# Signalling of gather arrival order and ring-slot release in the GNN kernel, with the plan values and waits that count them

A Trainium2 kernel in raw Bass, reviewed for correctness before it was run.

## The reference

~~~python
import numpy as np
import jax
import jax.numpy as jnp
def _softmax(x, axis=-1):
    return jax.nn.softmax(x, axis=axis)
def _gelu(x):
    return jax.nn.gelu(x, approximate=True)
def _silu(x):
    return jax.nn.silu(x)
def _sigmoid(x):
    return jax.nn.sigmoid(x)
def _layernorm(x, axis=-1, eps=1e-05):
    m = jnp.mean(x, axis=axis, keepdims=True)
    v = jnp.var(x, axis=axis, keepdims=True)
    return (x - m) / jnp.sqrt(v + eps)
def _scatter_add(tgt, idx, src, axis=0):
    return tgt.at[idx].add(src)
def _segment_sum(src, seg, n):
    return jax.ops.segment_sum(src, seg, n)
kernel_name = 'mk_gnn_preln_d2_gnn_r16_5e939a'
def setup_inputs(seed: int=0):
    np.random.seed(seed)
    _w = jnp.asarray
    def _rec_inputs():
        import jax
        import jax.numpy as jnp
        _gk = jax.random.key(seed)
        x = -0.0003713 + 1 * jax.random.normal(jax.random.fold_in(_gk, 1), (6250, 256), jnp.float32)
        _s = jax.random.randint(jax.random.fold_in(_gk, 2), (50000,), 0, 6250, jnp.int32)
        _d = jax.random.randint(jax.random.fold_in(_gk, 3), (50000,), 0, 6250, jnp.int32)
        _loop = jnp.arange(6250, dtype=jnp.int32)
        src = jnp.concatenate([_s, _d, _loop])
        dst = jnp.concatenate([_d, _s, _loop])
        _o = jnp.argsort(dst, stable=True)
        src = src[_o]
        dst = dst[_o]
        edge_type_8 = jax.random.randint(jax.random.fold_in(_gk, 13), (106250,), 0, 8, jnp.int32)
        return (x, src, dst, edge_type_8)
    x, src, dst, edge_type_8 = _rec_inputs()
    def _L0_gnn_setup():
        import jax, jax.numpy as jnp
        import numpy as np
        N, E, D, R, L = (3125, 15625, 256, 8, 3)
        key = jax.random.key(seed)
        k = jax.random.split(key, 7)
        scale = 1.0 / np.sqrt(D)
        x = jax.random.normal(k[0], (N, D), dtype=jnp.float32)
        edge_index = jax.random.randint(k[1], (2, E), 0, N, dtype=jnp.int64)
        edge_type = jax.random.randint(k[2], (E,), 0, R, dtype=jnp.int64)
        W_rel = jax.random.normal(k[3], (L, R, D, D), dtype=jnp.float32) * scale
        W_root = jax.random.normal(k[4], (L, D, D), dtype=jnp.float32) * scale
        bias = jax.random.normal(k[5], (L, D), dtype=jnp.float32) * 0.02
        return {'x': x, 'edge_index': edge_index, 'edge_type': edge_type, 'W_rel': W_rel, 'W_root': W_root, 'bias': bias}
    _L0_gnn_all = _L0_gnn_setup()
    _L0_gnn_in = {k: v for k, v in _L0_gnn_all.items() if k in ('W_rel', 'W_root', 'bias')}
    del _L0_gnn_all
    def _L1_gnn_setup():
        import jax, jax.numpy as jnp
        import numpy as np
        N_NODES = 6250
        N_EDGES = 200000
        IN_F = 256
        OUT_F = 256
        NEG_SLOPE = 0.2
        key = jax.random.key(seed)
        ks = jax.random.split(key, 8)
        x = jax.random.normal(ks[0], (N_NODES, IN_F), dtype=jnp.float32)
        Wv = jax.random.normal(ks[1], (IN_F, OUT_F), dtype=jnp.float32) / np.sqrt(IN_F)
        bv = jnp.zeros((OUT_F,), dtype=jnp.float32)
        wq = jax.random.normal(ks[2], (OUT_F,), dtype=jnp.float32) / np.sqrt(OUT_F)
        bq = jnp.zeros((), dtype=jnp.float32)
        wk = jax.random.normal(ks[3], (OUT_F,), dtype=jnp.float32) / np.sqrt(OUT_F)
        bk = jnp.zeros((), dtype=jnp.float32)
        src = jax.random.randint(ks[4], (N_EDGES,), 0, N_NODES, dtype=jnp.int32)
        dst = jax.random.randint(ks[5], (N_EDGES,), 0, N_NODES, dtype=jnp.int32)
        return {'x': x, 'Wv': Wv, 'bv': bv, 'wq': wq, 'bq': bq, 'wk': wk, 'bk': bk, 'src': src, 'dst': dst}
    _L1_gnn_all = _L1_gnn_setup()
    _L1_gnn_in = {k: v for k, v in _L1_gnn_all.items() if k in ('Wv', 'bv', 'wq', 'bq', 'wk', 'bk')}
    del _L1_gnn_all
    return {'x': x, 'src': src, 'dst': dst, 'edge_type_8': edge_type_8, 'L0_gnn_W_rel': _L0_gnn_in['W_rel'], 'L0_gnn_W_root': _L0_gnn_in['W_root'], 'L0_gnn_bias': _L0_gnn_in['bias'], 'L1_gnn_Wv': _L1_gnn_in['Wv'], 'L1_gnn_bv': _L1_gnn_in['bv'], 'L1_gnn_wq': _L1_gnn_in['wq'], 'L1_gnn_bq': _L1_gnn_in['bq'], 'L1_gnn_wk': _L1_gnn_in['wk'], 'L1_gnn_bk': _L1_gnn_in['bk']}
def reference(x, src, dst, edge_type_8, L0_gnn_W_rel, L0_gnn_W_root, L0_gnn_bias, L1_gnn_Wv, L1_gnn_bv, L1_gnn_wq, L1_gnn_bq, L1_gnn_wk, L1_gnn_bk):
    import jax
    import jax.numpy as jnp
    def _L0_gnn_ref(x, edge_index, edge_type, W_rel, W_root, bias):
        import jax, jax.numpy as jnp
        import numpy as np
        N, E, D, R, L = (3125, 15625, 256, 8, 3)
        src, dst = (edge_index[0], edge_index[1])
        n_layers = W_rel.shape[0]
        for l in range(n_layers):
            xr = jnp.einsum('nd,rde->rne', x, W_rel[l])
            msg = xr[edge_type, src]
            agg = jax.ops.segment_sum(msg, dst, num_segments=x.shape[0])
            x = jax.nn.relu(agg + x @ W_root[l] + bias[l])
        return x
    def _L1_gnn_ref(x, Wv, bv, wq, bq, wk, bk, src, dst):
        import jax, jax.numpy as jnp
        import numpy as np
        N_NODES = 6250
        N_EDGES = 200000
        IN_F = 256
        OUT_F = 256
        NEG_SLOPE = 0.2
        n = x.shape[0]
        h = x @ Wv + bv
        q = h @ wq + bq
        k = h @ wk + bk
        e = q[src] + k[dst]
        c = jnp.where(e > 0, e, NEG_SLOPE * e)
        m = jax.ops.segment_max(c, dst, num_segments=n)
        ex = jnp.exp(c - m[dst])
        s = jax.ops.segment_sum(ex, dst, num_segments=n)
        attn = ex / s[dst]
        msg = h[src] * attn[:, None]
        out = jax.ops.segment_sum(msg, dst, num_segments=n)
        return out
    edge_index = jnp.stack([src, dst])
    h = jnp.maximum(_layernorm(x, axis=-1), 0.0)
    x = x + _L0_gnn_ref(h, edge_index, edge_type_8, L0_gnn_W_rel, L0_gnn_W_root, L0_gnn_bias)
    h = jnp.maximum(_layernorm(x, axis=-1), 0.0)
    x = x + _L1_gnn_ref(h, L1_gnn_Wv, L1_gnn_bv, L1_gnn_wq, L1_gnn_bq, L1_gnn_wk, L1_gnn_bk, src, dst)
    return x
_drawn_inputs = setup_inputs
def setup_inputs(seed=0):
    import zlib
    import numpy as np
    out = dict(_drawn_inputs(seed))
    spreads = {'L1_gnn_bv': (0.0, 0.8)}
    factors = {'L0_gnn_bias': 8.0, 'L1_gnn_Wv': 4.965, 'L1_gnn_wq': 8.0, 'L1_gnn_wk': 8.0}
    for name, (base, spread) in spreads.items():
        noise = np.random.default_rng([zlib.crc32(name.encode()), seed]).standard_normal(out[name].shape)
        drawn = base * np.exp(spread * noise) if base else spread * noise
        out[name] = jnp.asarray(drawn.astype(out[name].dtype))
    for name, factor in factors.items():
        out[name] = (out[name] * factor).astype(out[name].dtype)
    return out
~~~

## The kernel before

This version passed the check below.

Parts that the change does not touch are left out, as marked.

~~~python
import numpy as np
import concourse.bass as bass
from concourse import mybir
from contextlib import ExitStack
F32 = mybir.dt.float32
I32 = mybir.dt.int32
ALU = mybir.AluOpType
ACT = mybir.ActivationFunctionType
AX = mybir.AxisListType
P = 128
EPS = 1e-5
SLOPE = 0.2
FAR = 1e30
LEAST_MAX = -1e29
def gnn_program(nc, x, src, dst, etype, w_rel, w_root, bias, wv, bv, wq, bq, wk, bk, out):
    N, D = x.shape
    E = src.shape[0]
    L, R = w_rel.shape[0], w_rel.shape[1]
    K = D // P
    NT = (N + P - 1) // P
    LAST = N - (NT - 1) * P
    PAIRS = NT // 2
    assert NT % 2 == 1 and D == K * P and R % 2 == 0
    USES = [PAIRS + 1, PAIRS]
    TROWS = NT * P * R
    HROW = D + 4
    TW = R * D
    RUN = -(-E // (16 * P)) * 16
    RUNS, RUN_TAIL = E // RUN, E % RUN
    LOOPS = -(-(N // P + 5) // 8) * 8
    KEPT = -(-(RUN - N // P + 4) // 4) * 4
    COUNT_BITS, PLACE_BITS, CODE_BITS = LOOPS.bit_length(), 8, 16
    PLACE_AT, CODE_AT = COUNT_BITS, COUNT_BITS + PLACE_BITS
    assert 0 < RUNS < P and LOOPS <= RUN and KEPT <= RUN and TROWS <= 1 << CODE_BITS and CODE_AT + CODE_BITS < 31
    NCH = -(-(RUNS * KEPT + min(RUN_TAIL, KEPT)) // P)
    KM = -(-NCH // P)
    COLS = KM * P
    FIRST_BLOCKS = (KM + 1) // 2
    GROUP = 4
    CH = NCH
    GROUPS = -(-CH // GROUP)
    RINGS = 10
    RING = GROUP * RINGS
    MEAN = -(-(E - N) * P // N)
    SLOTS = -(-(MEAN + P) // P) + 1
    HELD = SLOTS + 1
    PIECES = -(-HELD // GROUP)
    LAG = 8
    PART_ENDS = (1, PIECES - 1)
    PARTS = len(PART_ENDS)
    SECOND_PART = (PART_ENDS[0] + 1) * GROUP
    AT_ONCE = 7
    RELEASES = GROUPS - RINGS
    HALF = -(-GROUPS // 2)
    STEP = min(SLOTS, (CH - SLOTS) // NT)
    FARB = -(-RUN // HELD)
    FAR_EDGES = FARB * HELD * P
    FAR_PAD = FAR_EDGES // P - RUN
    PLAN = -(-(SLOTS + PIECES) // 8) * 8
    BATCH = 16
    PARTED = 1
    assert SLOTS <= CH and HELD + 2 * GROUP <= RING and HALF <= P and CH <= COLS and 0 < FAR_PAD and FIRST_BLOCKS <= KM
    assert PIECES == -(-SLOTS // GROUP)
    assert (2 * SLOTS - 1 - SECOND_PART + GROUP - 1) // GROUP <= LAG < RINGS and PIECES >= 3
    assert 1 < KM and FIRST_BLOCKS * P <= 512
    PAD_DST = 1e6
    RINGS_PAST = CH // RING
    def slots_of(c, end=HELD):
        return range(GROUP * c, min(GROUP * (c + 1), end))
    def gathered(c):
        return slots_of(c, SLOTS)
    def chunks_of(n):
        return range(GROUP * n, min(GROUP * (n + 1), CH))
    def gathers_to(l, n):
        of_ring = range(n % RINGS, GROUPS, RINGS)
        return sum(len(chunks_of(g)) * (l + (g <= n)) for g in of_ring)
    tables = [nc.dram_tensor(f"table{l}", (TROWS, D), F32, kind="Internal").ap() for l in range(L)]
    tables_by_node = [t.rearrange("(n r) d -> n (r d)", r=R) for t in tables]
    h_table = nc.dram_tensor("h_table", (NT * P, HROW), F32, kind="Internal").ap()
    features = nc.dram_tensor("features", (NT * P, K * P), F32, kind="Internal").ap()
    need_dram = nc.dram_tensor("need_dram", (2 * HALF,), I32, kind="Internal").ap()
    kept_code = nc.dram_tensor("kept_code", (P * KEPT,), F32, kind="Internal").ap()
    kept_dst = nc.dram_tensor("kept_dst", (P * KEPT,), F32, kind="Internal").ap()
    far_lists = [nc.dram_tensor(f"far_{name}_list", (FAR_EDGES,), I32, kind="Internal").ap() for name in ("code", "src", "dst")]
    ctx = ExitStack()
    with ctx:
        def sb(name, shape, dt=F32):
            return ctx.enter_context(nc.sbuf_tensor(name, shape, dt))
        def sem(name):
            return ctx.enter_context(nc.semaphore(name))
        def sems(name, n):
            return [sem(f"{name}{k}") for k in range(n)]
        WIDTH = HELD * P
        root = sb("root", [P, NT, D])
# ... lines 95 to 97 left out
        stage = sb("stage", [P, 2, TW])
        code = sb("code", [P, COLS], I32)
        dst_T = sb("dst_T", [P, COLS])
        local = sb("local", [P, NT + 1, HELD])
# ... lines 102 to 104 left out
        loop_code = sb("loop_code", [P, LOOPS])
        loop_index, loop_part = sb("loop_index", [P, LOOPS], I32), sb("loop_part", [P, LOOPS], I32)
        loop_node, loop_base, loop_kind = (sb(name, [P, LOOPS]) for name in ("loop_node", "loop_base", "loop_kind"))
        node_masks = sb("node_masks", [P, 2, GROUP, P])
        tile_kinds = sb("tile_kinds", [P, 2, GROUP, NT])
        sound = sb("sound", [P, 1])
        z = sb("z", [P, 2, D])
# ... lines 112 to 138 left out
        tile_base = sb("tile_base", [P, NT + 1])
        starts = sb("starts", [1, NT], I32)
        plan = sb("plan", [1, NT * PLAN], I32)
        need = sb("need", [1, 2 * HALF], I32)
        extra_blocks = sb("extra_blocks", [1, 1], I32)
        far_index = sb("far_index", [P, HELD], I32)
        far_dst = sb("far_dst", [P, HELD], I32)
        far_local = sb("far_local", [P, HELD])
        weights = wide[:, 0:K * (R + 1) * D].rearrange("p (k w) -> p k w", k=K)
# ... lines 148 to 192 left out
        CREDIT = 1
        CONSTS = 10
        sum_ps = [ctx.enter_context(nc.psum_tensor(f"sum_ps{b}", [P, 512], F32)) for b in range(2)]
        turn_ps = ctx.enter_context(nc.psum_tensor("turn_ps", [P, K, P], F32))
        NB = R // 2 + 1
        bank = [ctx.enter_context(nc.psum_tensor(f"bank{q}", [P, 512], F32)) for q in range(NB)]
# ... lines 199 to 216 left out
        broken_marked, broken_reduced, broken_summed, broken_copied = (
            sem("broken_marked"), sem("broken_reduced"), sem("broken_summed"), sem("broken_copied"))
        plan_marked, plan_reduced, need_reduced = sem("plan_marked"), sem("plan_reduced"), sem("need_reduced")
        need_kept, need_loaded = sem("need_kept"), sem("need_loaded")
        plan_ready = sem("plan_ready")
# ... lines 222 to 235 left out
        features_stored, features_loaded = sems("features_stored", 2), sems("features_loaded", 2)
        landed = sems("landed", RINGS)
        in_order = sem("in_order")
        added = sem("added")
        released = sem("released")
        mask_ready = sems("mask_ready", 2)
        mask_distance = sems("mask_distance", 2)
# ... lines 243 to 281 left out
        EDGE_LOADS = 8
        FAR_STORES = 6
        CHUNK_LOADS = 2 * (bool(KEPT // P) + bool(KEPT % P))
        code_i = desk[:, RUN * 3:RUN * 4].bitcast(I32)
        dst_kept = desk[:, 0:COLS]
        def columns(t, c):
            return t[:, GROUP * P * c:min(GROUP * P * (c + 1), WIDTH)]
        def tile_added(l, tile):
            return CREDIT + (l * NT + tile + 1) * PARTS
        def bank_of_table(l, q):
            return tables_by_node[l][(NT - 1) * P:NT * P, 512 * q:512 * (q + 1)]
        def table_stored(l, b, uses):
            return 16 * (CREDIT + uses + (l * (R // 2 - 1) if b == (NT - 1) % 2 else 0))
        AT_MOST_GROUPS = (1 << GROUPS.bit_length()) - 1
        AT_MOST_PARTS = (1 << (NT * PARTS).bit_length()) - 1
        def load_plan(eng, i):
            _, values = nc.values_load_multi_w_load_instructions(
                plan[0:1, bass.ds(i * PLAN, PLAN)], engines=[eng.engine], min_val=0, max_val=(RING - 1) * HROW,
                skip_runtime_bounds_check_because="ring offsets and group counts, clamped where they are computed")
            return values[0:SLOTS], [groups & AT_MOST_GROUPS for groups in values[SLOTS:SLOTS + PIECES]]
        loaded_extra = {}
        def load_extra_blocks(eng):
            eng.wait_ge(plan_ready, 1)
            loaded_extra[eng.engine] = eng.value_load(extra_blocks[0:1, 0:1], min_val=0, max_val=FARB)
        def extra(eng):
            return loaded_extra[eng.engine]
# ... lines 308 to 318 left out
        full_n = [HALF, 2, NT]
        plan_rows = plan[:, :].rearrange("p (t s) -> p t s", s=PLAN)
        SOME = min(9, NT // 2 | 1)
        LATER = (NT - SOME) // 2
        FIRST_CLOSING = 4 if PAIRS >= 20 else 1
        FIRST_STEP = 27 if PAIRS >= 20 else 2 * PAIRS
# ... lines 325 to 346 left out
        def _(pool):
# ... lines 348 to 392 left out
            for to, of, first in ((dst_i, dst, 0), (next_i, dst, 1), (src_i, src, 0), (type_i, etype, 0)):
                rest = E - first - RUNS * RUN
                pool.dma_start(to[0:RUNS, :], of[first:first + RUNS * RUN].rearrange("(p e) -> p e", e=RUN)
                               ).then_inc(edges_loaded, 16)
                pool.dma_start(to[RUNS:RUNS + 1, 0:rest], of[first + RUNS * RUN:E].unsqueeze(0)).then_inc(edges_loaded, 16)
            pool.wait_ge(edges_loaded, 16 * EDGE_LOADS)
            for k, (whole, pad) in enumerate(((None, pad_zero), (src_i, pad_zero), (dst_i, pad_dst))):
# ... lines 400 to 448 left out
            at_start = first_f[0:1, :]
            step(pool.tensor_tensor(passed, at_start.unsqueeze(2).to_broadcast([1, NT, RINGS_PAST]),
                                    ring_starts.unsqueeze(1).to_broadcast([1, NT, RINGS_PAST]), ALU.subtract))
            pool.tensor_scalar(passed, passed, 0.0, None, ALU.is_ge).then_inc(plan_marked, 1)
            by_piece = [1, NT, PIECES]
            step(pool.tensor_tensor(piece_ends, at_start.unsqueeze(2).to_broadcast(by_piece),
                                    piece_end.unsqueeze(1).to_broadcast(by_piece), ALU.add))
            pool.tensor_copy(piece_ends_i, piece_ends).then_inc(plan_marked, 1)
            step(pool.tensor_tensor(past, limit.unsqueeze(2).to_broadcast(full_n),
                                    first_f[0:HALF, :].unsqueeze(1).to_broadcast(full_n), ALU.subtract))
            step(pool.tensor_scalar(need_sum, past, 0.0, None, ALU.is_ge))
            step(pool.tensor_tensor(need_sum, need_sum, parts_to.unsqueeze(1).to_broadcast(full_n), ALU.mult))
            step(pool.tensor_scalar(past, past, float(SECOND_PART), None, ALU.is_ge))
            pool.tensor_tensor(need_sum, need_sum, past, ALU.add).then_inc(plan_marked, 1)
# ... lines 463 to 474 left out
            step(pool.tensor_tensor(local[:, 0:NT, 0:SLOTS], local[:, 0:NT, 0:SLOTS],
                                    tile_base[:, 0:NT].unsqueeze(2).to_broadcast([P, NT, SLOTS]), ALU.subtract))
            pool.wait_ge(plan_reduced, 2)
            by_slot = [1, NT, SLOTS]
            offsets = slot_at.rearrange("p (t s) -> p t s", s=SLOTS)
            rounded = wraps.rearrange("p (t s) -> p t s", s=SLOTS)
            step(pool.tensor_scalar(rounds, rounds, -float(RING), None, ALU.mult))
            step(pool.tensor_tensor(rounds, rounds, at_start, ALU.add))
            step(pool.tensor_tensor(offsets, rounds.unsqueeze(2).to_broadcast(by_slot),
                                    slot_number.unsqueeze(1).to_broadcast(by_slot), ALU.add))
            step(pool.tensor_scalar(rounded, offsets, float(RING), -float(RING), ALU.is_ge, ALU.mult))
            step(pool.tensor_tensor(offsets, offsets, rounded, ALU.add))
            step(pool.tensor_scalar(plan_rows[:, :, 0:SLOTS], offsets, float(HROW), None, ALU.mult))
            pool.wait_ge(need_reduced, 1)
            step(pool.tensor_copy(need_i, need_f))
            pool.dma_start(need_dram.rearrange("(r j) -> r j", j=2), need_i).then_inc(need_kept, 16)
            pool.wait_ge(need_kept, 16)
            pool.dma_start(need[0:1, :], need_dram.unsqueeze(0)).then_inc(need_loaded, 16)
            pool.wait_ge(need_loaded, 16)
            pool.wait_ge(code_ready, 2)
            pool.wait_ge(far_kept, 16 * FAR_STORES)
            pool.memset(credit[:, 95:96], 0.0).then_inc(plan_ready, 1)
            load_extra_blocks(pool)
            def gather_pass(l, table, width):
                if l:
                    pool.wait_ge(in_order, l * GROUPS)
                for n in range(GROUPS):
                    if n >= RINGS:
                        pool.wait_ge(released, l * RELEASES + n - RINGS + 1)
                    for c in chunks_of(n):
                        pool.indirect_dma_start(
                            slot(c % RING, width), None, table,
                            bass.IndirectOffsetOnAxis(ap=code[:, c:c + 1], axis=0)).then_inc(landed[n % RINGS], 16)
            def wait_tables(l):
                for b in range(2):
                    pool.wait_ge(stored[b], table_stored(l + 1, b, USES[b] * (l + 1)))
            def far_gather(k, number, listed, landed_here, indices, table, width):
                settle(pool, number + 1)
                pool.wait_ge(listed, number + 1)
                for to, of in ((far_index, indices), (far_dst, far_lists[2])):
                    pool.dma_start(to[:, :], of[bass.ds(k * (HELD * P), HELD * P)].rearrange("(s p) -> p s", p=P),
                                   allow_slow_non_contiguous=True).then_inc(far_dma, 16)
                pool.wait_ge(far_dma, 32)
                for s in range(HELD):
                    pool.indirect_dma_start(
                        slot(s, width), None, table,
                        bass.IndirectOffsetOnAxis(ap=far_index[:, s:s + 1], axis=0)).then_inc(far_dma, 16)
                pool.wait_ge(far_dma, 16 * (HELD + 2))
                pool.inc_swdge_sem([far_dma], [16 * (HELD + 2)], mode="sub")
                pool.sem_inc(landed_here, 1)
            nb = extra(pool)
            for l in range(L):
# ... lines 527 to 545 left out
        def _(sp):
            def load_first_weights(q):
                for k in range(K):
                    sp.dma_start(weights[:, k, 512 * q:512 * (q + 1)].rearrange("p (r e) -> p r e", e=D),
                                 w_rel[0, 512 // D * q:512 // D * (q + 1), k * P:(k + 1) * P, :].rearrange("r p e -> p r e")
                                 ).then_inc(first_weights[q], 16)
            def load_root_weights(l):
                for k in range(K):
                    to = weights[:, k, R * D:(R + 1) * D] if l else first_root[:, k, :]
                    sp.dma_start(to, w_root[l, k * P:(k + 1) * P, :]).then_inc(weights_loaded, 16)
                sp.dma_start(bias_row[:, :], bias[l:l + 1, :].to_broadcast([P, D])).then_inc(weights_loaded, 16)
            def load_weights(l):
                for k in range(K):
                    sp.dma_start(weights[:, k, 0:R * D].rearrange("p (r e) -> p r e", r=R),
                                 w_rel[l, :, k * P:(k + 1) * P, :].rearrange("r p e -> p r e")
                                 ).then_inc(weights_loaded, 16)
                load_root_weights(l)
            def store_table(i, use, b):
                for q in range(R // 2):
                    sp.wait_ge(evacuated[q], CREDIT + i + 1)
                sp.dma_start(tables_by_node[0][bass.ds(i * P, P), :], stage[:, b, :]).then_inc(stored[b], 16)
            def load_start(first, end, arrives):
                sp.dma_start(root[:, first:end, :], x[first * P:end * P, :].rearrange("(n p) d -> p n d", p=P)
                             ).then_inc(arrives, 16)
            def load_later(i, j, b, last=False):
                rows = LAST if last else P
                base = (NT - 1) * P if last else i * P
                sp.wait_ge(x_later[b], 16 * CREDIT + 16 * j)
                sp.dma_start(root[0:rows, i, :], x[bass.ds(base, rows), :]).then_inc(x_later[b], 16)
            load_start(0, 1, x_first)
            for q in range(2):
# ... lines 577 to 580 left out
            load_root_weights(0)
            sp.wait_ge(consts_ready, CONSTS)
            for row, of in ((bv_row, bv), (wq_row, wq), (wk_row, wk)):
                sp.dma_start(row[:, :], of.unsqueeze(0).to_broadcast([P, D])).then_inc(params_loaded, 16)
            for k, of in enumerate((bq, bk)):
                sp.dma_start(bqk[:, k:k + 1], of.unsqueeze(0).to_broadcast([P, 1])).then_inc(params_loaded, 16)
            def store_features(i, j, b):
                sp.wait_ge(xT_ready[b], j + 1)
                sp.dma_start(features[bass.ds(i * P, P), :], xT[:, b, :, :].rearrange("p k n -> p (k n)")
                             ).then_inc(features_stored[b], 16)
            def before_layers(i, j, b):
# ... lines 592 to 603 left out
            store_features(NT - 1, PAIRS, 0)
            for q in range(R // 2):
                sp.wait_ge(evacuated[q], CREDIT + NT)
                sp.dma_start(bank_of_table(0, q), stage[:, 0, 512 * q:512 * (q + 1)]).then_inc(stored[0], 16)
            for b in range(2):
                sp.wait_ge(features_stored[b], 16 * CREDIT + 16 * USES[b])
            sp.wait_ge(plan_ready, 1)
            sp.wait_ge(need_loaded, 16)
            def relay(l):
                counts = []
                for n in range(GROUPS):
                    sp.wait_ge(landed[n % RINGS], 16 * gathers_to(l, n))
                    sp.sem_inc(in_order, 1)
                    m = n - LAG
                    if 0 <= m < RELEASES:
                        if m % BATCH == 0:
                            end = min(m + BATCH, GROUPS)
                            _, counts = nc.values_load_multi_w_load_instructions(
                                need[0:1, m:end], engines=[sp.engine], min_val=1, max_val=NT * PARTS,
                                skip_runtime_bounds_check_because="counts of parts, largest over the tiles")
                        value = (counts[m % BATCH] & AT_MOST_PARTS) + (CREDIT + l * NT * PARTS)
                        settle(sp, value)
                        sp.wait_ge(added, value)
                        sp.sem_inc(released, 1)
            for l in range(L):
                for q in range(NB):
                    sp.wait_ge(evacuated[q], CREDIT + NT * (l + 1))
                for b in range(2):
                    sp.wait_ge(stored[b], table_stored(l + 1, b, USES[b] * (l + 1)))
                if l < L - 1:
                    load_weights(l + 1)
                else:
                    for k in range(K):
                        sp.dma_start(wv_sb[:, k, :], wv[k * P:(k + 1) * P, :]).then_inc(params_loaded, 16)
                relay(l)
            relay(L)
            for b in range(2):
                sp.wait_ge(out_stored[b], 16 * CREDIT + 16 * USES[b])
        @block.vector
        def _(dve):
            for k, counted_by_type in enumerate((root_step, back_step)):
                nc.vector.memset(credit[:, 92 + k:93 + k], 0.0).then_inc(counted_by_type, R)
            by_one = (*z_ready, *turned, *transformed, *h_ready, *evacuated, *h_biased, *scored, *out_ready,
                      *attn_ready, added, far_done, f_done, f_scored, f_attn)
            for k, counted_by_one in enumerate(by_one):
                nc.vector.memset(credit[:, k:k + 1], 0.0).then_inc(counted_by_one, CREDIT)
            by_dma = (*stored, *h_stored, *out_stored, *features_stored, *x_later)
            for k, counted_by_dma in enumerate(by_dma, len(by_one)):
                nc.vector.memset(credit[:, k:k + 1], 0.0).then_inc(counted_by_dma, 16 * CREDIT)
# ... lines 653 to 751 left out
            def join_words():
                dve.wait_ge(coded, 1)
                in_order_step(nc.vector.tensor_copy(words, loop_rest))
                in_order_step(nc.vector.tensor_tensor(moved, code_i, step_up, ALU.mult))
                in_order_step(nc.vector.tensor_scalar(moved, moved, CODE_AT, None, ALU.logical_shift_left))
            def list_loop_codes():
                in_order_step(nc.vector.tensor_tensor(words, words, moved, ALU.bitwise_or))
                in_order_step(nc.vector.scalar_tensor_tensor(loop_rest, code_i, 1.0, is_loop, ALU.add, ALU.mult))
            def find_movers(bit):
                in_order_step(nc.vector.tensor_scalar(moved, words, 31 - bit, 31, ALU.logical_shift_left,
                                                      ALU.arith_shift_right))
                in_order_step(nc.vector.tensor_tensor(moved, moved, words, ALU.bitwise_and))
            def move_up(bit):
# ... lines 765 to 785 left out
            def read_loops():
                in_order_step(nc.vector.tensor_scalar(loop_index[:, :], loop_code[:, :], -1.0, None, ALU.add))
                in_order_step(nc.vector.tensor_scalar(loop_part[:, :], loop_index[:, :], R.bit_length() - 1, P - 1,
                                                      ALU.arith_shift_right, ALU.bitwise_and))
                in_order_step(nc.vector.tensor_copy(loop_node[:, :], loop_part[:, :]))
                in_order_step(nc.vector.tensor_scalar(loop_part[:, :], loop_index[:, :], R.bit_length() - 1, -P,
                                                      ALU.arith_shift_right, ALU.bitwise_and))
                in_order_step(nc.vector.tensor_copy(loop_base[:, :], loop_part[:, :]))
                in_order_step(nc.vector.tensor_scalar(loop_part[:, :], loop_index[:, :], R - 1, None, ALU.bitwise_and))
# ... lines 795 to 806 left out
                nc.vector.tensor_reduce(count, other, AX.X, ALU.add).then_inc(counted, 1)
            def keep_code():
                dve.wait_ge(code_turned, 1)
                first = FIRST_BLOCKS * P
                nc.vector.tensor_copy(code[:, 0:first], sum_ps[0][:, 0:first]).then_inc(code_ready, 1)
                nc.vector.tensor_copy(code[:, first:COLS], sum_ps[1][:, 0:COLS - first]).then_inc(code_ready, 1)
            def any_broken():
                dve.wait_ge(broken_marked, 1)
                in_order_step(nc.vector.tensor_reduce(broken_p, meets.rearrange("p t m -> p (t m)"), AX.X, ALU.max))
                nc.vector.tensor_tensor(broken_p, broken_p, bad, ALU.max).then_inc(broken_reduced, 1)
            def plan_sums():
                dve.wait_ge(plan_marked, 3)
                nc.vector.tensor_scalar(plan_rows[:, :, SLOTS:SLOTS + PIECES], piece_ends_i, GROUP.bit_length() - 1, None,
                                        ALU.arith_shift_right).then_inc(plan_reduced, 1)
                nc.vector.tensor_reduce(rounds, passed, AX.X, ALU.add).then_inc(plan_reduced, 1)
                nc.vector.tensor_reduce(need_f, need_sum, AX.X, ALU.max).then_inc(need_reduced, 1)
            dve.wait_ge(x_first, 16)
            first_norm(0, 0, 0)
            dve.wait_ge(x_some, 16)
            closings = (find_loops, count_loops, make_words, measure_runs, join_words, list_loop_codes,
                        *(lambda bit=bit, step=step: step(bit) for bit in range(COUNT_BITS)
                          for step in (find_movers, move_up)), read_codes, read_places)
            takings = tuple(lambda k=k: take_loops(k) for k in range(LOOPS // 8))
            before_layers_at(tile_before_layers, (
                (SOME // 2 * 2, from_here_later), *((closing(k), step) for k, step in enumerate(closings)),
                (place(0), chunk_ranges), (place(1), keep_code),
# ... lines 833 to 835 left out
            for k in range(LOOPS):
                g, at_pair = divmod(k, GROUP)
                if at_pair == 0 and g >= 2:
                    dve.wait_ge(loops_added, g - 1)
                nc.vector.tensor_scalar(node_masks[:, g % 2, at_pair, :], node_row[:, :], loop_node[:, k:k + 1], None,
                                        ALU.is_equal).then_inc(node_masks_ready, 1)
                nc.vector.tensor_scalar(tile_kinds[:, g % 2, at_pair, :], tile_base[:, 0:NT], loop_base[:, k:k + 1],
                                        loop_kind[:, k:k + 1], ALU.is_equal, ALU.mult).then_inc(node_masks_ready, 1)
            dve.wait_ge(loops_added, LOOPS // GROUP)
            in_order_step(nc.vector.tensor_scalar(loop_type[:, :], bank[NB - 1][:, 0:NT], sound[:, 0:1], None, ALU.mult))
            for t in range(R):
# ... lines 847 to 857 left out
            def far_block(k, i, number, listed, landed_here, localised):
                dve.sem_inc(listed, 1)
                settle(dve, number + 1)
                dve.wait_ge(landed_here, number + 1)
# ... lines 862 to 865 left out
            def far_conv_block(number, k, i):
                far_block(k, i, number, far_listed, far_landed, far_localised)
                nc.vector.tensor_tensor(masks[:, 0, :, :], node_row[:, :].unsqueeze(1).to_broadcast(full),
                                        far_local[:, :].unsqueeze(2).to_broadcast(full), ALU.is_equal
                                        ).then_inc(far_mask, 1)
                dve.wait_ge(far_aggregated, number + 1)
# ... lines 872 to 908 left out
            def sum_and_normalise(i, j, b, last=False):
                settle(dve, tile_added(L - 1, i))
                dve.wait_ge(added, tile_added(L - 1, i))
                nc.vector.tensor_tensor(summed[:, :], sum_ps[b][:, 0:D], root[:, i, :], ALU.add
                                        ).then_inc(summed_ready, 1)
                dve.wait_ge(summed_ready, i + 1)
                dve.wait_ge(x_loaded[b], 16 * (j + 1))
                nc.vector.scalar_tensor_tensor(root[:, i, :], summed[:, :], 0.0, x_tile[:, b, :], ALU.max, ALU.add
                                               ).then_inc(residual_ready, 1)
                settle(dve, i + 1)
                dve.wait_ge(residual_ready, i + 1)
                statistics(root[:, i, :], NT + i)
                normalise(root[:, i, :], L * USES[b] + j, b)
                if last:
                    dve.wait_ge(in_order, L * GROUPS)
                    nc.vector.tensor_scalar(code[:, :], code[:, :], R.bit_length() - 1, None, ALU.arith_shift_right
                                            ).then_inc(code_shifted, 1)
            def to_attention(i, j, b):
                dve.wait_ge(h_ready[b], CREDIT + j + 1)
                dve.wait_ge(h_stored[b], 16 * CREDIT + 16 * j)
                nc.vector.tensor_tensor(h_row[:, b, 0:D], bank[b][:, 0:D], bv_row[:, :], ALU.add
                                        ).then_inc(h_biased[b], 1)
                dve.wait_ge(h_biased[b], CREDIT + j + 1)
                for k, (row, to) in enumerate(((wq_row, product), (wk_row, summed))):
                    last = nc.vector.scalar_tensor_tensor(to, h_row[:, b, 0:D], 1.0, row[:, :], ALU.mult, ALU.mult,
                                                          accum_out=denom[:, k:k + 1])
                last.then_inc(dot_ready, 1)
# ... lines 936 to 955 left out
            def far_attention_block(phase, k, i, number, passed):
                far_block(k, i, number, f_listed, f_landed, f_localised)
                nc.vector.tensor_tensor(masks[:, 0, :, :], node_row[:, :].unsqueeze(1).to_broadcast(full),
                                        far_local[:, :].unsqueeze(2).to_broadcast(full), ALU.not_equal
                                        ).then_inc(f_mask, 1)
                dve.wait_ge(f_mask, number + 1)
# ... lines 962 to 995 left out
                dve.wait_ge(f_aggregated, applied + 1)
                nc.vector.scalar_tensor_tensor(root[:, i, :], sum_ps[0][:, 0:D], denom[:, 2:3], root[:, i, :],
                                               ALU.mult, ALU.add).then_inc(f_done, 1)
                settle(dve, CREDIT + number + 1)
                dve.wait_ge(f_done, CREDIT + number + 1)
            for b in range(2):
                dve.wait_ge(turned[b], CREDIT + (L + 1) * USES[b])
            with dve.If(nb > 0):
                dve.wait_ge(code_shifted, 1)
                attention_phases(dve, far_attention_block)
            def lower_piece(where, j, b, c):
                slots, groups = where
                settle(dve, L * GROUPS + groups[c])
                dve.wait_ge(others_ready[b], PIECES * j + c + 1)
                dve.wait_ge(in_order, L * GROUPS + groups[c])
                if c == PIECES - 1:
                    dve.wait_ge(own_loaded[b], 16 * (j + 1))
                for s in slots_of(c):
                    source = ring[:, bass.ds(slots[s] + D, 1)] if s < SLOTS else own_rows[:, b, D:D + 1]
                    last = nc.vector.tensor_scalar(masks[:, b, s, :], masks[:, b, s, :], -FAR, source, ALU.mult, ALU.add)
                last.then_inc(masked[b], 1)
            def leaky_piece(i, b, c):
                settle(dve, PIECES * i + c + 1)
                dve.wait_ge(scaled, PIECES * i + c + 1)
                leaky(i, b, c).then_inc(scored[c], 1)
            def max_piece(i, b, c):
                settle(dve, CREDIT + i + 1)
# ... lines 1023 to 1054 left out
            MIDDLE = PIECES - 1
# ... lines 1056 to 1073 left out
        def _(act):
# ... lines 1075 to 1265 left out
            LATE = PIECES - 2
# ... lines 1267 to 1308 left out
        def _(pe):
# ... lines 1310 to 1334 left out
            AHEAD = list(range(NB - 2))
            REST = list(range(NB - 2, NB))
            FIRST_REST = REST[:-1]
# ... lines 1338 to 1364 left out
            transform(NT - 1, PAIRS, 0, AHEAD + FIRST_REST, first=True)
            for g in range(LOOPS // GROUP):
                pe.wait_ge(node_masks_ready, 2 * GROUP * (g + 1))
                for k in range(GROUP):
                    last = nc.tensor.matmul(bank[NB - 1][:, 0:NT], node_masks[:, g % 2, k, :], tile_kinds[:, g % 2, k, :],
                                            start=(g == k == 0), stop=(g == LOOPS // GROUP - 1 and k == GROUP - 1))
                last.then_inc(loops_added, 1)
            load_extra_blocks(pe)
# ... lines 1373 to 1384 left out
                    further(pe, lambda k, i: far_conv_block((l * nb + k) * NT + i))
            def at_offset(offset):
                return ring[:, bass.ds(offset, D)]
            def sum_tile(l, where, j, b, pieces=range(PIECES)):
                slots, groups = where
                use = l * USES[b] + j
                if l == 0 and pieces[0] == 0:
                    pe.wait_ge(features_loaded[b], 16 * (use + 1))
                    for k in range(K):
                        nc.tensor.matmul(sum_ps[b][:, 0:D], first_T[:, b, k, :], first_root[:, k, :],
                                         start=(k == 0), stop=False)
                for c in pieces:
                    settle(pe, l * GROUPS + groups[c])
                    pe.wait_ge(mask_ready[b], use + 1)
                    pe.wait_ge(in_order, l * GROUPS + groups[c])
                    for s in gathered(c):
                        last = nc.tensor.matmul(sum_ps[b][:, 0:D], masks[:, b, s, :], at_offset(slots[s]),
                                                start=(s == 0 and l > 0), stop=(s == SLOTS - 1))
                    if c in PART_ENDS:
                        last.then_inc(added, 1)
            def turn_sum(l, j, b):
                turn((l + 1) * USES[b] + j, b)
            def next_table(l, i, j, b, upcoming=None):
                if l == 0 and i < NT - 1:
                    settle(pe, loops_done(i + 1, R))
                    pe.wait_ge(back_step, loops_done(i + 1, R))
                return transform((l + 1) * NT + i, (l + 1) * USES[b] + j, b, AHEAD + REST,
# ... lines 1412 to 1463 left out
            def turn_scores(b, c):
                for s in slots_of(c):
                    last = nc.tensor.transpose(score_ps[c % 2][:, s % GROUP * P:(s % GROUP + 1) * P], masks[:, b, s, :],
                                               ident[:, :])
                return last
            def turn_back(b, c):
                for s in slots_of(c):
                    last = nc.tensor.transpose(attn_ps[c % 2][:, s % GROUP * P:(s % GROUP + 1) * P],
                                               scores[b][:, s * P:(s + 1) * P], ident[:, :])
                return last
# ... lines 1474 to 1502 left out
            LATEST = [max(c for c in range(PIECES) if c % 2 == parity) for parity in range(2)]
# ... lines 1504 to 1533 left out
_INS = ['x', 'src', 'dst', 'edge_type_8', 'L0_gnn_W_rel', 'L0_gnn_W_root', 'L0_gnn_bias', 'L1_gnn_Wv', 'L1_gnn_bv',
        'L1_gnn_wq', 'L1_gnn_bq', 'L1_gnn_wk', 'L1_gnn_bk']
def kernel(**inputs):
# ... lines 1537 to 1540 left out
    for name in _INS:
        a = np.ascontiguousarray(inputs[name])
        arrays[f"in_{name}_dram"] = a
        args.append(nc.dram_tensor(f"in_{name}_dram", a.shape, mybir.dt.from_np(a.dtype), kind="ExternalInput").ap())
    args.append(nc.dram_tensor("out_0_dram", inputs['x'].shape, F32, kind="ExternalOutput").ap())
# ... lines 1546 to 1549 left out
~~~

## The change

The sync engine relays gather completions to the other engines through `in_order`, and hands ring slots back to the gather queue through `released`. This version posts each of those signals as the completion of a small DMA into a marker tensor, `order_marks` or `release_marks`, instead of as a bare semaphore increment. A DMA completion counts 16, so the static waits, the piece counts in `plan` and their mask are scaled by 16. The sync engine waits for every marker at the end.

~~~diff
--- before.py
+++ after.py
@@ -78,8 +78,10 @@
     tables_by_node = [t.rearrange("(n r) d -> n (r d)", r=R) for t in tables]
     h_table = nc.dram_tensor("h_table", (NT * P, HROW), F32, kind="Internal").ap()
     features = nc.dram_tensor("features", (NT * P, K * P), F32, kind="Internal").ap()
     need_dram = nc.dram_tensor("need_dram", (2 * HALF,), I32, kind="Internal").ap()
+    order_marks = nc.dram_tensor("order_marks", (1, (L + 1) * GROUPS), I32, kind="Internal").ap()
+    release_marks = nc.dram_tensor("release_marks", (1, (L + 1) * RELEASES), I32, kind="Internal").ap()
     kept_code = nc.dram_tensor("kept_code", (P * KEPT,), F32, kind="Internal").ap()
     kept_dst = nc.dram_tensor("kept_dst", (P * KEPT,), F32, kind="Internal").ap()
     far_lists = [nc.dram_tensor(f"far_{name}_list", (FAR_EDGES,), I32, kind="Internal").ap() for name in ("code", "src", "dst")]
     ctx = ExitStack()
@@ -291,9 +293,9 @@
         def bank_of_table(l, q):
             return tables_by_node[l][(NT - 1) * P:NT * P, 512 * q:512 * (q + 1)]
         def table_stored(l, b, uses):
             return 16 * (CREDIT + uses + (l * (R // 2 - 1) if b == (NT - 1) % 2 else 0))
-        AT_MOST_GROUPS = (1 << GROUPS.bit_length()) - 1
+        AT_MOST_GROUPS = (1 << (16 * GROUPS).bit_length()) - 1
         AT_MOST_PARTS = (1 << (NT * PARTS).bit_length()) - 1
         def load_plan(eng, i):
             _, values = nc.values_load_multi_w_load_instructions(
                 plan[0:1, bass.ds(i * PLAN, PLAN)], engines=[eng.engine], min_val=0, max_val=(RING - 1) * HROW,
@@ -496,12 +498,12 @@
             pool.memset(credit[:, 95:96], 0.0).then_inc(plan_ready, 1)
             load_extra_blocks(pool)
             def gather_pass(l, table, width):
                 if l:
-                    pool.wait_ge(in_order, l * GROUPS)
+                    pool.wait_ge(in_order, 16 * l * GROUPS)
                 for n in range(GROUPS):
                     if n >= RINGS:
-                        pool.wait_ge(released, l * RELEASES + n - RINGS + 1)
+                        pool.wait_ge(released, 16 * (l * RELEASES + n - RINGS + 1))
                     for c in chunks_of(n):
                         pool.indirect_dma_start(
                             slot(c % RING, width), None, table,
                             bass.IndirectOffsetOnAxis(ap=code[:, c:c + 1], axis=0)).then_inc(landed[n % RINGS], 16)
@@ -612,9 +614,10 @@
             def relay(l):
                 counts = []
                 for n in range(GROUPS):
                     sp.wait_ge(landed[n % RINGS], 16 * gathers_to(l, n))
-                    sp.sem_inc(in_order, 1)
+                    mark = l * GROUPS + n
+                    sp.dma_start(order_marks[:, mark:mark + 1], need_dram[0:1].unsqueeze(0)).then_inc(in_order, 16)
                     m = n - LAG
                     if 0 <= m < RELEASES:
                         if m % BATCH == 0:
                             end = min(m + BATCH, GROUPS)
@@ -623,9 +626,10 @@
                                 skip_runtime_bounds_check_because="counts of parts, largest over the tiles")
                         value = (counts[m % BATCH] & AT_MOST_PARTS) + (CREDIT + l * NT * PARTS)
                         settle(sp, value)
                         sp.wait_ge(added, value)
-                        sp.sem_inc(released, 1)
+                        mark = l * RELEASES + m
+                        sp.dma_start(release_marks[:, mark:mark + 1], need_dram[0:1].unsqueeze(0)).then_inc(released, 16)
             for l in range(L):
                 for q in range(NB):
                     sp.wait_ge(evacuated[q], CREDIT + NT * (l + 1))
                 for b in range(2):
@@ -636,8 +640,10 @@
                     for k in range(K):
                         sp.dma_start(wv_sb[:, k, :], wv[k * P:(k + 1) * P, :]).then_inc(params_loaded, 16)
                 relay(l)
             relay(L)
+            sp.wait_ge(in_order, 16 * (L + 1) * GROUPS)
+            sp.wait_ge(released, 16 * (L + 1) * RELEASES)
             for b in range(2):
                 sp.wait_ge(out_stored[b], 16 * CREDIT + 16 * USES[b])
         @block.vector
         def _(dve):
@@ -815,10 +821,10 @@
                 in_order_step(nc.vector.tensor_reduce(broken_p, meets.rearrange("p t m -> p (t m)"), AX.X, ALU.max))
                 nc.vector.tensor_tensor(broken_p, broken_p, bad, ALU.max).then_inc(broken_reduced, 1)
             def plan_sums():
                 dve.wait_ge(plan_marked, 3)
-                nc.vector.tensor_scalar(plan_rows[:, :, SLOTS:SLOTS + PIECES], piece_ends_i, GROUP.bit_length() - 1, None,
-                                        ALU.arith_shift_right).then_inc(plan_reduced, 1)
+                nc.vector.tensor_scalar(plan_rows[:, :, SLOTS:SLOTS + PIECES], piece_ends_i, GROUP.bit_length() - 1, 4,
+                                        ALU.arith_shift_right, ALU.logical_shift_left).then_inc(plan_reduced, 1)
                 nc.vector.tensor_reduce(rounds, passed, AX.X, ALU.add).then_inc(plan_reduced, 1)
                 nc.vector.tensor_reduce(need_f, need_sum, AX.X, ALU.max).then_inc(need_reduced, 1)
             dve.wait_ge(x_first, 16)
             first_norm(0, 0, 0)
@@ -919,9 +925,9 @@
                 dve.wait_ge(residual_ready, i + 1)
                 statistics(root[:, i, :], NT + i)
                 normalise(root[:, i, :], L * USES[b] + j, b)
                 if last:
-                    dve.wait_ge(in_order, L * GROUPS)
+                    dve.wait_ge(in_order, 16 * L * GROUPS)
                     nc.vector.tensor_scalar(code[:, :], code[:, :], R.bit_length() - 1, None, ALU.arith_shift_right
                                             ).then_inc(code_shifted, 1)
             def to_attention(i, j, b):
                 dve.wait_ge(h_ready[b], CREDIT + j + 1)
@@ -1004,11 +1010,11 @@
                 dve.wait_ge(code_shifted, 1)
                 attention_phases(dve, far_attention_block)
             def lower_piece(where, j, b, c):
                 slots, groups = where
-                settle(dve, L * GROUPS + groups[c])
+                settle(dve, 16 * L * GROUPS + groups[c])
                 dve.wait_ge(others_ready[b], PIECES * j + c + 1)
-                dve.wait_ge(in_order, L * GROUPS + groups[c])
+                dve.wait_ge(in_order, 16 * L * GROUPS + groups[c])
                 if c == PIECES - 1:
                     dve.wait_ge(own_loaded[b], 16 * (j + 1))
                 for s in slots_of(c):
                     source = ring[:, bass.ds(slots[s] + D, 1)] if s < SLOTS else own_rows[:, b, D:D + 1]
@@ -1393,11 +1399,11 @@
                     for k in range(K):
                         nc.tensor.matmul(sum_ps[b][:, 0:D], first_T[:, b, k, :], first_root[:, k, :],
                                          start=(k == 0), stop=False)
                 for c in pieces:
-                    settle(pe, l * GROUPS + groups[c])
+                    settle(pe, 16 * l * GROUPS + groups[c])
                     pe.wait_ge(mask_ready[b], use + 1)
-                    pe.wait_ge(in_order, l * GROUPS + groups[c])
+                    pe.wait_ge(in_order, 16 * l * GROUPS + groups[c])
                     for s in gathered(c):
                         last = nc.tensor.matmul(sum_ps[b][:, 0:D], masks[:, b, s, :], at_offset(slots[s]),
                                                 start=(s == 0 and l > 0), stop=(s == SLOTS - 1))
                     if c in PART_ENDS:
~~~

## The check

The check is the build for the chip, then a run in the instruction-level simulator with its race detector on. The run must end, and the outputs must be finite and agree with the reference within bounds. The ways it can end:

A. it passes
B. a data race: two accesses to the same memory (SBUF, PSUM or DRAM) that nothing orders, a PSUM bank conflict among them
C. a semaphore race: a wait that different increments can meet, or an increment or clear that is not ordered with a wait and can change what the wait sees
D. deadlock or hang: instructions wait on each other for ever, whether the build finds the cycle, the simulator stops, or the run times out
E. NaN or inf turns up in an output or on the way
F. wrong values: finite, but they differ from the reference by more than the check allows
G. a read of memory that was never written or still holds another tile's data, or an access out of bounds
H. the build refuses the kernel: no space, an operand or instruction that the hardware rules do not allow, or a check of the builder such as low-precision accumulation
I. the chip stops the program with an error

## The review, before the run

**Sizes.** E = 106250 and N = 6250 give RUN = 832, KEPT = 788, NCH = 787, GROUPS = 197, RELEASES = 187 and L = 3.

**Units.**
- The plan value becomes `(piece_ends >> 2) << 4`, at most 197·16 = 3152.
- `AT_MOST_GROUPS` becomes 4095, so no bit is lost. The load bound (RING − 1)·HROW = 39·260 = 10140 still covers it.
- Both ALU operations are integer shifts on int32, and other code already chains shifts this way.
- Final counts are 16·4·197 = 12608 for `in_order` and 16·4·187 = 11968 for `released`. Each equals the number of marker DMAs times 16, so the closing waits can be met.
- All visible waits are scaled: `gather_pass`, `sum_and_normalise`, `lower_piece`, `sum_tile`. A wait in the old unit in the omitted lines would be too weak, but none is visible.

**Marker memory.** Each mark writes its own column: `l * GROUPS + n` or `l * RELEASES + m`, both inside the tensor. No bytes are written twice and nobody reads them. The source `need_dram[0:1]` is written before `need_kept`, the pool waits for that, and SP then waits for `need_loaded`. The read is therefore initialised and ordered. Shapes (1,1) and dtype I32 match on both sides.

**Pass boundaries.** `pool.wait_ge(in_order, 16 * l * GROUPS)` needs every earlier mark. The next pass's marks sit behind gathers that follow this wait. The DVE wait at `16 * L * GROUPS` is similar, because `code_shifted` gates the attention gathers. Both are exact.

**Waits inside a pass: `in_order`.** This place deserves the least trust.
- Before, SP executed `sp.sem_inc(in_order, 1)` itself, so the increments had program order and value k meant exactly the first k groups.
- Now the increment belongs to `sp.dma_start(order_marks...).then_inc(in_order, 16)`, and SP goes straight on to the next `landed` wait. Nothing makes SP wait for mark n before it issues mark n+1.
- For n = 0..7 no `added` wait intervenes either, since `m = n - LAG` is negative. The first ten groups need no `released`. Eight marks may therefore be in flight together on one semaphore.
- PE waits in the middle of this with `pe.wait_ge(in_order, 16 * l * GROUPS + groups[c])`. For a count of 16·2, marks 0 and 1 can meet it, but so can marks 0 and 2, or engine increments of several marks mixed together.
- The Trainium skill's DMA page states that completion is not FIFO per issuing engine, and that two in-flight DMAs sharing one semaphore let a wait pass on the later one's increments.

**`released`.** Release m+1 is issued at n = m+9, with no wait for release m's completion. Group m+9 needs only release m−1. Both release marks can thus be outstanding when the pool waits for `16 * (l * RELEASES + m + 1)`, and either may supply the count.

**Does the ambiguity damage data?** By argument, no. Any count above 16n requires mark n to have been issued, and SP issues it only after `landed` for group n. The ring data would be right, and numerics are unchanged. The detector still has to assign increments to a wait, and here different unordered DMA increments satisfy it.

The rest of the kernel avoids this pattern. It has ten `landed` semaphores for the ring's ten groups of slots, and pairs for `stored`, `h_stored` and `features_stored`. `load_later` waits on `x_later[b]` before each reissue. The old relay existed precisely to turn unordered DMA completions into an ordered counter.

**Hang.** Inside `relay`, marks depend on `landed` and `added`. The LAG and ring margins are unchanged, and extra DMA latency closes no cycle.

**What could save it.** If the detector treats DMAs of one SP queue as completing in issue order, every wait is exact again and the kernel passes.

Chances: A 0.20, B 0.06, C 0.66, D 0.03, E 0.005, F 0.01, G 0.01, H 0.02, I 0.005.

Forecast: C

## The result

The version failed with a semaphore race.

~~~text
SemaphoreRace: PE (I-91712) waits for semaphore $184 in_order >= 16, which can be met by SP (I-11847) (incremented it to 16) and also by SP (I-11855) (incremented it to 80): on hardware the wait may pass after either.
~~~

## The repair

A later version passed the same check. Against the failing version:

~~~diff
--- before.py
+++ after.py
@@ -610,30 +610,34 @@
             for b in range(2):
                 sp.wait_ge(features_stored[b], 16 * CREDIT + 16 * USES[b])
             sp.wait_ge(plan_ready, 1)
             sp.wait_ge(need_loaded, 16)
             def relay(l):
                 counts = []
                 for n in range(GROUPS):
                     sp.wait_ge(landed[n % RINGS], 16 * gathers_to(l, n))
                     mark = l * GROUPS + n
+                    if mark:
+                        sp.wait_ge(in_order, 16 * mark)
                     sp.dma_start(order_marks[:, mark:mark + 1], need_dram[0:1].unsqueeze(0)).then_inc(in_order, 16)
                     m = n - LAG
                     if 0 <= m < RELEASES:
                         if m % BATCH == 0:
                             end = min(m + BATCH, GROUPS)
                             _, counts = nc.values_load_multi_w_load_instructions(
                                 need[0:1, m:end], engines=[sp.engine], min_val=1, max_val=NT * PARTS,
                                 skip_runtime_bounds_check_because="counts of parts, largest over the tiles")
                         value = (counts[m % BATCH] & AT_MOST_PARTS) + (CREDIT + l * NT * PARTS)
                         settle(sp, value)
                         sp.wait_ge(added, value)
                         mark = l * RELEASES + m
+                        if mark:
+                            sp.wait_ge(released, 16 * mark)
                         sp.dma_start(release_marks[:, mark:mark + 1], need_dram[0:1].unsqueeze(0)).then_inc(released, 16)
             for l in range(L):
                 for q in range(NB):
                     sp.wait_ge(evacuated[q], CREDIT + NT * (l + 1))
                 for b in range(2):
                     sp.wait_ge(stored[b], table_stored(l + 1, b, USES[b] * (l + 1)))
                 if l < L - 1:
                     load_weights(l + 1)
                 else:
~~~

## Which parts matter

Each of these was run through the same check:

- only the part of the repair at lines 619 to 619 (from `sp.dma_start(order_marks[:, mark:mark + 1], need_dram[0:1].unsqueeze(0`) of the failing version: failed with a semaphore race ("SemaphoreRace: SP (I-11921) increments semaphore 186:released from 16 to 32 and is not ordered after Pool (I-805)'s wait for it >= 16, which can be met by SP (I-11911) (incremented it to 16) and also by this update: on hardware the wait may pass after either.")
- only the part of the repair at lines 631 to 631 (from `sp.dma_start(release_marks[:, mark:mark + 1], need_dram[0:1].unsqueeze`) of the failing version: failed with a semaphore race, as before

## Why

**The fault.** Each order signal is now `sp.dma_start(order_marks[:, mark:mark + 1], need_dram[0:1].unsqueeze(0)).then_inc(in_order, 16)`. SP issues it and moves on without waiting for its completion. In the first version `sp.sem_inc(in_order, 1)` was executed by SP itself, in program order. Now each increment belongs to an independent DMA completion, and inside a pass nothing orders a mark's completion after that of the mark before it.

For n = 0 to 7 the release branch is not entered, because `m = n - LAG` is negative with LAG = 8. The first ten groups also need no `released` wait on the pool side. Several order marks can therefore be outstanding on `in_order` together.

**The message.** PE waits for `in_order >= 16`. In `sum_tile` the wait is `16 * l * GROUPS + groups[c]`, so 16 means l = 0 and a plan value of one group. The tool lists two increments that can meet it: SP I-11847, which took the count to 16, and SP I-11855, which took it to 80.

A count of 80 is five marks. The two instruction numbers differ by 8, which fits marks 0 and 4 if each early trip is two instructions, a wait and a DMA. Nothing makes mark 4 wait for mark 0 to land, so its 16 could be the one that satisfies the wait. The tool names the increment to 80 rather than the one to 32; nothing shown settles why.

**`released` has the same fault.** Release m is a DMA issued at trip n = m + 8, and release m+1 does not wait for it. With only the `in_order` part repaired, the check stopped at the increment of `released` from 16 to 32, which could also meet Pool's wait for 16.

**The repair.** Two lines do the work, each under `if mark:`.
- `sp.wait_ge(in_order, 16 * mark)` holds mark n until all earlier marks have been counted in full.
- `sp.wait_ge(released, 16 * mark)` does the same for release marks.

With one DMA at a time on each semaphore, only the k-th mark can take the count to 16k, so every wait on these two semaphores has one possible cause. The mark numbers run on through all four passes, `l * GROUPS + n` and `l * RELEASES + m`, so the rule holds across pass boundaries too.

The part runs show that both lines are needed. The `in_order` line alone moved the failure to `released`. The `released` line alone left a semaphore race, reported as before.

This is a cure, not a silencing: it adds the missing order between increments. It also puts a DMA completion between consecutive marks; the cost in time is not run.

**Lines with no part in it.** The repaired version keeps the marker tensors, the `AT_MOST_GROUPS` mask, the shift by 4 in `plan_sums`, every scaled wait and the two closing waits on SP. It passes with all of them unchanged. Undoing the whole change would return to the first version, which passed.

## On a chip

The ambiguity is real on a chip: the Trainium skill's DMA page says completions are not FIFO per issuing engine, and a one-element HWDGE transfer adds 15 to its semaphore at once, so two issued marks already give 30. By the code, ring data should still be safe, because a count of 16k needs k marks issued and SP issues each only after its `landed` or `added` wait. Harm is therefore not expected, but this was not run on a chip.

## The review in hindsight

The forecast was right. The deciding step was to ask what orders mark n+1 after mark n: "Nothing makes SP wait for mark n before it issues mark n+1." Counting the trips where `m` is negative then showed that several marks could be outstanding at once. The same question was put to `released`, and the part run with only `in_order` repaired confirmed that second race.

One step was left loose. The review spoke of "engine increments of several marks mixed together" without working out the transfer's shape. The marker is one element, so k = 1 and 15 of its 16 counts arrive at issue. Two issued marks then meet a wait for 16 before either has landed, which is a sharper case than the one described.

## What to carry to other kernels

When a sequencer's own semaphore increment is replaced by a DMA completion, program order of the increments is lost; scaling the counts by 16 does not bring it back. For each such semaphore, ask whether a second DMA can be issued before the first has been counted in full. If it can, and a wait asks for less than the total of what is in flight, wait for the running total before issuing the next, or give each in-flight DMA its own semaphore. Check every semaphore converted in the same change, since repairing `in_order` alone here only moved the report to `released`.
